# A change to a kernel

A Trainium2 kernel in raw Bass. Each change is traced through the code before it is run; then its result is given, and at the end why.

## The inputs

From the reference program:

~~~python
kernel_name = 'mk_conv_preact_d2_conv_nchw768_r2_ae757d'
~~~

The reference program's inputs, by name, type and shape:

~~~text
x: float32 [8, 384, 32, 32]
L0_conv_w_qkv: float32 [1152, 384]
L0_conv_w_proj: float32 [384, 384]
L0_conv_b_proj: float32 [384]
L1_conv_proj_w: float32 [384, 384, 3, 3]
L1_conv_proj_b: float32 [384]
L1_conv_off_w: float32 [18, 384, 3, 3]
L1_conv_off_b: float32 [18]
L1_conv_mask_w: float32 [9, 384, 3, 3]
L1_conv_mask_b: float32 [9]
L1_conv_gamma: float32 [384]
L1_conv_beta: float32 [384]
~~~

## The kernel

This version passes the check below. Parts that the changes do not touch are left out, as marked.

~~~python
import concourse.bass as bass
from concourse import mybir
from contextlib import ExitStack
import numpy as np
BATCH, CH, HW, PIX = 8, 384, 32, 1024
PART = 128
CT = CH // PART
HEADS, HD = 8, 48
PAIRS = HEADS // 2
HEAD_B = 64
PAIR_ROWS = HEAD_B + HD
QK_COLS = PAIR_ROWS + 1
GN_GROUPS = 32
GN_EPS, BN_EPS = 1e-5, 1e-5
TAPS, KX, KY = 9, 3, 3
MAX_OFF = HW // 4
NEAR_OFF = 3
OFF_CH = 3 * TAPS
LO_ROW, GRID_ROW = 32, 64
ONES_ROW = GRID_ROW + 2 * TAPS
CONV_TILES = PART // LO_ROW
HALF = 512
QT = PIX // PART
TILE_ROWS = HW // QT
VCOL = 2 * HD + 1
SCALE = HD ** -0.5
W_SCALE = 256.0
W_UN = 1.0 / W_SCALE
MAX_ROW, MAX_UNIT = HD, 16.0
P_BUFS, LAG = 4, 3
PAD = HW + 2
STEPS = HEADS * QT
UNITS = 2 * TAPS
BOX_R, BOX_C = 8, 16
BOX_Y, BOX_X = HW // BOX_R, HW // BOX_C
BOXES = BOX_Y * BOX_X
HALF_ROWS = HALF // HW
UNIT_COUNT = 8
START_BANKS = 8
HX_COLS = 400
CONVS = 3 * CT * CT
M_COLS = 1120
def unit(u):
    half, tap = divmod(u, TAPS)
    return (half,) + divmod(tap, KY)
def column_window(u, g, reach):
    kx = unit(u)[1]
    return max(0, BOX_C * g + 1 - kx - reach), min(HW, BOX_C * (g + 1) + 1 - kx + reach)
def row_windows(u, reach):
    half, _, ky = unit(u)
    base = half * HALF_ROWS
    rows = [(r, max(0, BOX_R * r + 1 - ky - reach - base), min(HALF_ROWS, BOX_R * (r + 1) + 1 - ky + reach - base))
            for r in range(BOX_Y)]
    return [(r, lo, hi) for r, lo, hi in rows if lo < hi]
# ... lines 55 to 75 left out
def per_unit(reach):
    return 4 if reach == NEAR_OFF else 8
def ring(reach):
    return 4 if reach == NEAR_OFF else 2
def weight(reach):
    return UNIT_COUNT // per_unit(reach)
def ahead(u, c, reach):
    return divmod(u * per_unit(reach) + c + ring(reach), per_unit(reach))
GROUPS_AT, SHIFT_AT = 18, 20
STATS_AT = {4 + 2 * n: n for n in range(2 * CT)}
NORM_AT = {24: 0, 32: 1, 40: 2}
TRANSPOSE_AT = {38: ("oT", 0, 0), 39: ("oT", 0, 1), 54: ("oT", 1, 0), 55: ("oT", 1, 1), 61: ("oT", 2, 0)}
BIAS_AT = {12: (0,), 13: (1,), 14: (2,)}
Y_AT, Y_STATS_AT = TAPS + 1, TAPS + 2
READERS = {"v": "AD", "qk": "AD", "max": "D", "maxT": "A", "gn": "D", "oT": "AD", "proj": "D", "comb": "AD",
           "pos": "A", "mask": "D", "reach": "D", "hx": "A", "hy": "D"}
QK = [("qk", i, w, h) for i in range(PAIRS) for w in range(2) for h in range(2)]
MAXIMA = [("max", i, n) for i in range(PAIRS) for n in range(4 * QT)]
DRAIN = QK[0:LAG + 1]
GN_FILL = QK[LAG + 1:LAG + 3]
POS_FILL = [("v", n) for n in range(6)]
HX_FILL = [("v", 6), ("v", 7)]
# ... lines 98 to 114 left out
SAMPLE_FILL, CONV_FILL = slot_fills()
LAST_MAX = [u for i in range(2) for u in range(UNITS) if MAXIMA[(i + 1) * 4 * QT - 1] in SAMPLE_FILL[u] + CONV_FILL[u]]
ALONE_AT = {1: 1, LAST_MAX[0]: 2, LAST_MAX[1]: 3}
def beside(u, start):
    fills = CONV_FILL[u] if start else []
    if u + 2 >= UNITS:
        return fills
    return [("pos", u + 2)] + fills[:1] + [("mask", u + 2)] + fills[1:]
def spots(n):
    return ([2, 6] + [13 + 13 * k // max(1, n - 2) for k in range(n - 2)])[:n]
def step_chunks(s, start):
    out = [TRANSPOSE_AT[s]] if s in TRANSPOSE_AT else []
    return out + ([("gn", 0)] if start and s == GROUPS_AT else [])
def with_readers(names):
    return [(n, READERS[n[0]], 1) for n in names]
def start_chunks():
    out = [("gn", 0)] + [("v", n) for n in range(QT)] + QK[0:4]
    maxima = list(MAXIMA)
    for n in range(4, len(QK)):
        out += [QK[n]] + maxima[:3]
        maxima = maxima[3:]
    for name in maxima:
        out.append(name)
    for i in range(PAIRS):
        last = out.index(MAXIMA[4 * QT * (i + 1) - 1])
        out.insert(min(last + 5, len(out)), ("maxT", i))
    return with_readers(out)
def batch_chunks(start):
    out = sum((step_chunks(s, start) for s in range(STEPS)), [])
    out += (DRAIN if start else []) + [("oT", CT - 1, 1)]
    out += [("proj", t, h) for t in range(CT) for h in range(2)]
    out += (GN_FILL[:1] if start else []) + [("gn", 1)] + (GN_FILL[1:] if start else [])
    fill = POS_FILL if start else [None] * len(POS_FILL)
    out += [fill[0], ("comb",), fill[1], fill[2], ("pos", 0), ("mask", 0), fill[3], ("reach",), fill[4], ("pos", 1),
            fill[5], ("mask", 1)]
    return with_readers([n for n in out if n])
# ... lines 151 to 168 left out
START = start_chunks()
BEFORE_TAPS, LAST_BEFORE = batch_chunks(True), batch_chunks(False)
if (len(BEFORE_TAPS) + len(tap_chunks(NEAR_OFF, True))) % 2:
    BEFORE_TAPS = [(("pass", ""), "", 1)] + BEFORE_TAPS
PER_BATCH = BEFORE_TAPS + tap_chunks(NEAR_OFF, True)
def reads(chunks, who):
    return sum(w for _, r, w in chunks if (r != "" if who == "F" else who in r))
class Section:
    def __init__(self, chunks, before, batch=0, banks=2):
        self.banks = banks
        self.chunks, self.follows, self.start = chunks, bool(before), len(before)
        self.index = {n: g for g, (n, _, _) in enumerate(chunks)}
        self.base = {w: batch * reads(PER_BATCH, w) + reads(before, w) for w in "FAD"}
    def at(self, name, who):
        return self.base[who] + reads(self.chunks[:self.index[name] + 1], who)
    def bank(self, name):
        return (self.start + self.index[name]) % self.banks
    def replaced(self, name):
        g = self.index[name] - self.banks
        if g >= 0:
            return [(w, self.base[w] + reads(self.chunks[:g + 1], w)) for w in self.chunks[g][1]]
        return [(w, self.base[w]) for w in "AD"] if self.follows else []
def start_section():
    return Section(START, [], banks=START_BANKS)
def before_taps(b, final=False):
    return Section(LAST_BEFORE if final else BEFORE_TAPS, START, b)
def tap_section(b, reach, final=False):
    return Section(tap_chunks(reach, not final), START + (LAST_BEFORE if final else BEFORE_TAPS), b)
# ... lines 197 to 200 left out
DVE_STEPS = [s for s in range(STEPS) if s % 2 == 0]
POOL_STEPS = [s for s in range(STEPS) if s not in DVE_STEPS]
START_LINKS, BATCH_LINKS = 3, 19
GN_LINKS = 3
PER_M = UNITS * UNIT_COUNT
PER_P = UNITS * CT
PER_HATS, PER_SPLIT_HATS = UNITS, UNITS - 1
BOTH = HEAD_B + OFF_CH
def build(nc, x, wqk, wv, wp, wd, wc, bias_p, bias_c, bias_d, gamma, beta, c16, grid, c32, out, x1_d, y_d):
    fp32, fp16, bf16 = mybir.dt.float32, mybir.dt.float16, mybir.dt.bfloat16
    ALU, ACT, AX = mybir.AluOpType, mybir.ActivationFunctionType, mybir.AxisListType
    ctx = ExitStack()
    with ctx:
        def sb(name, shape, dt):
            return ctx.enter_context(nc.sbuf_tensor(name, shape, dt))
        def sem(name):
            return ctx.enter_context(nc.semaphore(name))
        X1 = sb("X1", [128, CT, PIX], fp32)
        XA = sb("XA", [128, CT, 2, PIX], fp16)
        XB = sb("XB", [128, 2, CT, PIX], fp16)
        XP = sb("XP", [128, 2, CT, PAD, PAD], fp16)
        QK4 = sb("QK4", [128, 4, PAIRS, PIX], fp16)
        QH, QL, KH, KL = [QK4[:, n, :, :] for n in range(4)]
        QZ = sb("QZ", [128, 2, 2, PIX], fp16)
        VS = sb("VS", [128, QT, HEADS, VCOL + 1], fp16)
        P32 = sb("P32", [128, P_BUFS, PIX], fp32)
        PL = sb("PL", [128, P_BUFS, PIX], fp16)
        TAPW = CT * CH
        WALL = sb("WALL", [128, (2 * TAPS + 2) * TAPW], fp16)
        WQK = sb("WQK", [128, 2, CT, 2 * PAIRS, QK_COLS], fp16)
        WP = sb("WP", [128, 2, CT, CH], fp16)
        WC = sb("WC", [128, CT * TAPS, 2 * OFF_CH], fp16)
        SEL = sb("SEL", [128, 2 * TAPS + BOX_Y + BOX_X + 1, 128], fp16)
        C32 = sb("C32", [128, 128 + 128 + HEAD_B + 6], fp32)
        BIAS = sb("BIAS", [128, 4, CT], fp32)
        CBIAS = sb("CBIAS", [128, 2], fp32)
        MXP = sb("MXP", [128, 2, 2 * QT, 2], fp32)
        MX = sb("MX", [128, 2 * QT], fp32)
        MR = sb("MR", [2 * QT, 128], fp16)
        ORS = sb("ORS", [128, QT], fp32)
        ST6 = sb("ST6", [128, 6, 6], fp32)
        MV = sb("MV", [128, 2], fp32)
        GM = sb("GM", [128, 8], fp32)
        BST = sb("BST", [128, CT, 2 * BATCH, 6], fp32)
        BMV = sb("BMV", [128, CT, 2], fp32)
        BSC = sb("BSC", [128, 4, CT], fp32)
        POSS = sb("POSS", [128, PIX], fp16)
        RMX = sb("RMX", [128, 1], fp32)
        FAR = sb("FAR", [1, 2], mybir.dt.int32)
        FMX = sb("FMX", [1, 2], fp32)
        XR = XA[:, :, :, :].rearrange("p t a n -> p (t a n)").bitcast(fp32).rearrange("p (t n) -> p t n", t=CT)
        XN = P32[:, 0:CT, :]
        CV = P32[:, CT, :]
        TV = P32[:, CT, :]
        PHL = P32[:, 0:CT, :].bitcast(fp16).rearrange("p t n -> p (t n)") \
            .rearrange("p (b a t n) -> p b a t n", b=2, a=2, t=CT)
        PLF = PL[:, :, :].rearrange("p a n -> p (a n)")
        HX = PLF[:, 0:8 * HX_COLS].bitcast(fp32).rearrange("p (b g n) -> p b g n", b=2, g=BOX_X)
        H16 = PLF[:, 8 * HX_COLS:8 * HX_COLS + HALF]
        HL = sb("HL", [128, 2, HALF], fp16)
        XT = XB[:, :, :, :].rearrange("p a t n -> p (a t n)").rearrange("p (a j c) -> p a j c", a=2, j=BOXES)
        ON = XP[:, :, :, :, :].rearrange("p a t h w -> p (a t h w)")[:, 0:2 * CT * PIX].bitcast(fp32) \
            .rearrange("p (q c) -> p q c", q=QT)
        YS = XP[:, :, :, :, :].rearrange("p a t h w -> p (a t h w)")[:, 0:2 * CT * PIX].bitcast(fp32) \
# ... lines 265 to 267 left out
        CLIP, MSK = M32[0:BOTH, 0:HALF], M32[0:BOTH, HALF:2 * HALF]
        MHL = sb("MHL", [128, 2, M_COLS], fp16)
        WDH, WDL, WVO = 0, TAPS * TAPW, 2 * TAPS * TAPW
        SELP, SELM, SELY, SELX, ZERO = 0, TAPS, 2 * TAPS, 2 * TAPS + BOX_Y, 2 * TAPS + BOX_Y + BOX_X
        IDENT, GMAT, CMB, COL = C32[:, 0:128], C32[:, 128:256], C32[:, 256:256 + HEAD_B], 256 + HEAD_B
        IS_POS, IS_MASK, NEG_POS, IS_LO, MHALF, MAX_UNITS = [C32[:, COL + n:COL + n + 1] for n in range(6)]
        G = [ctx.enter_context(nc.psum_tensor(f"G{n}", [128, HALF], fp32)) for n in range(2)]
        R6 = ctx.enter_context(nc.psum_tensor("R6", [128, 6, HALF], fp32))
        G += [R6[:, n, :] for n in range(START_BANKS - 2)]
        ST = [R6[:, 2 * n:2 * n + 2, :].rearrange("p a n -> p (a n)") for n in range(2)]
        O = [R6[:, 4 + n, 0:QT * (HD + 1)].rearrange("p (q d) -> p q d", q=QT) for n in range(2)]
# ... lines 279 to 282 left out
        border_zero = sem("border_zero")
        w_high = sem("w_high")
        w_low = sem("w_low")
        x_in = sem("x_in")
# ... lines 287 to 292 left out
        gn_shift = sem("gn_shift")
# ... lines 294 to 296 left out
        xn_ready = sem("xn_ready")
# ... lines 298 to 301 left out
        xph_ready = sem("xph_ready")
        xpl_ready = sem("xpl_ready")
# ... lines 304 to 312 left out
        x1_out = sem("x1_out")
# ... lines 314 to 353 left out
        START_PIECES = CT + 1
# ... lines 355 to 357 left out
        def staged(n, k):
            src, cols, dst = pieces[n]
            s = stage[n % 3][:, 0:cols]
            if len(dst) == 2:
                return s.rearrange("p (m a d) -> p m a d", a=2, d=HD)[:, :, k, :]
            if dst[0][0].shape[1:] != s.shape[1:]:
                return s.rearrange("p (m d) -> p m d", d=OFF_CH)
            return s
        NP = len(pieces)
        QKF = QK4[:, :, :, :].rearrange("p a i n -> p (a i n)")
# ... lines 368 to 370 left out
        XS = len(x_ring)
        FINAL = [BATCH - 1] + list(range(BATCH - 1))
        def YF(k):
            if k % 4 == 0:
                return YS[:, :, :].rearrange("p t n -> p (t n)")
            return WALL[:, (k % 4 - 1) * 2 * CT * PIX:k % 4 * 2 * CT * PIX].bitcast(fp32)
        def XF(k):
            return x_ring[k % XS]
        X1F, YSF = x_ring[0], YS[:, :, :].rearrange("p t n -> p (t n)")
        SELF = SEL[:, :, :].rearrange("p a n -> p (a n)")
        START_NAMES = [n for n, _, _ in START]
        def cols_of(h):
            return slice(h * HALF, (h + 1) * HALF)
        def high_view(s):
            return P32[:, s % P_BUFS, :].bitcast(bf16).rearrange("p (n two) -> p n two", two=2)[:, :, 1]
        def slot(u, c, reach):
            size = M_COLS // ring(reach)
            return (u * per_unit(reach) + c) % ring(reach) * size
        def in_boxes(a):
            return a.rearrange("p (g y x) -> p g y x", g=BOX_X, x=BOX_C)
        def inside(a):
            return a[:, 1:HW + 1, 1:HW + 1].rearrange("p y (g x) -> p g y x", g=BOX_X)
        def tap_sections(eng, b, final):
            near, far = [tap_section(b, reach, final) for reach in (NEAR_OFF, MAX_OFF)]
            near.base = far.base = {w: eng.snap(v) for w, v in near.base.items()}
            return {NEAR_OFF: near, MAX_OFF: far}
        def by_reach(eng, far, taps):
            with eng.If(far < 1):
                taps(NEAR_OFF)
            with eng.Else():
                taps(MAX_OFF)
        block = ctx.enter_context(nc.Block())
        @block.sync
        def _(sp):
            def load_x(b):
                sp.dma_start(X1F, x[bass.ds(b, 1), :, :].rearrange("a p n -> (a p) n")).then_inc(x_in, 16)
            def load_next(b):
                sp.dma_start(XR.rearrange("p t n -> p (t n)"),
                             x[bass.ds(b, 1), :, :].rearrange("a p n -> (a p) n")).then_inc(xa_in, 16)
            def maxima_row(i):
                for hd in range(2):
                    sp.dma_start(QH[hd * HEAD_B + MAX_ROW:hd * HEAD_B + MAX_ROW + 1, i, :],
                                 MR[hd * QT:(hd + 1) * QT, :]).then_inc(maxrow_in, 16)
            def load_piece(n):
                if n >= 3:
                    sp.wait_ge(w_low, n - 2)
                sp.dma_start(stage[n % 3][:, 0:pieces[n][1]], pieces[n][0]).then_inc(stage_in[n % 3], 16)
            for n in range(3):
                load_piece(n)
            load_next(0)
            sp.dma_start(C32[:, :], c32).then_inc(consts_in, 16)
            load_piece(3)
            sp.dma_start(SELF, c16).then_inc(consts_in, 16)
            for n, a in enumerate((bias_p, bias_d, gamma, beta)):
                sp.dma_start(BIAS[:, n, :], a).then_inc(consts_in, 16)
            sp.wait_ge(cleared, 1)
            for r in (0, HEAD_B):
                sp.dma_start(CBIAS[r:r + OFF_CH, 0:1], bias_c).then_inc(consts_in, 16)
            sp.dma_start(POSS[GRID_ROW:ONES_ROW + 1, :], grid[0:2 * TAPS + 1, :]).then_inc(consts_in, 16)
            load_x(0)
            for n in range(START_PIECES, NP):
                load_piece(n)
            def x1_done(b, final):
                sp.wait_ge(dve_read, before_taps(b, final).at(("proj", CT - 1, 1), "D"))
            for i in range(PAIRS):
                sp.wait_ge(act_read, start_section().at(("maxT", i), "A"))
                maxima_row(i)
            if BATCH > 1:
                with sp.Fori(0, BATCH - 1) as b:
                    load_next(b + 1)
                    x1_done(b, False)
                    sp.dma_start(x1_d[bass.ds(b, 1), :, :].rearrange("a p n -> (a p) n"), X1F).then_inc(x1_out, 16)
                    sp.wait_ge(xn_ready, b * 3 + 3)
                    sp.wait_ge(x1_out, b * 16 + 16)
                    load_x(b + 1)
                    for i in range(PAIRS):
                        sp.wait_ge(act_read, tap_section(b, NEAR_OFF).at(("maxT", i), "A"))
                        maxima_row(i)
            x1_done(BATCH - 1, True)
            for k in range(1, min(XS, BATCH)):
                sp.dma_start(XF(k), x1_d[FINAL[k], :, :]).then_inc(xf_in[k % XS], 16)
            sp.wait_ge(y_stats, BATCH)
            if BATCH > 1:
                sp.wait_ge(y_out, BATCH * 16)
            for k in range(1, BATCH):
                if k >= 4:
                    sp.wait_ge(out_done[k % 4], 16 * (k // 4))
                sp.dma_start(YF(k), y_d[FINAL[k], :, :]).then_inc(yf_in[k % 4], 16)
                if k >= XS:
                    sp.wait_ge(added, k - XS + 1)
                    sp.dma_start(XF(k), x1_d[FINAL[k], :, :]).then_inc(xf_in[k % XS], 16)
        @block.gpsimd
        def _(pool):
            XPV = XP[:, :, :, :, :].rearrange("p a t h w -> p (a t) h w")
            def group_rstd(count):
                pool.wait_ge(gn_var, count)
                pool.tensor_tensor(GM[:, 4:5], GM[:, 3:4], MHALF, ALU.pow).then_inc(gn_rstd, 1)
            wqk_cols = WQK[:, :, :, :, :].rearrange("p a t m n -> p (a t m) n")
            pool.memset(wqk_cols[:, :, HD:HEAD_B], 0.0)
# ... lines 470 to 478 left out
            def batch(b, final):
                for s in POOL_STEPS:
                    pool.wait_ge(p_exp, b * STEPS + s + 1)
                    pool.tensor_tensor(PL[:, s % P_BUFS, :], P32[:, s % P_BUFS, :], high_view(s),
                                       ALU.subtract).then_inc(p_low_pool, 1)
                    if not final and s == GROUPS_AT + 1:
                        group_rstd(b * 2 + 2)
                pool.wait_ge(chunk_full, before_taps(b, final).at(("oT", CT - 1, 1), "F"))
                zeros = SEL[:, ZERO, 0:PAD].unsqueeze(1).to_broadcast([128, 2 * CT, PAD])
                pool.tensor_tensor(XPV[:, :, 0, :], zeros, zeros, ALU.add)
                pool.memset(XPV[:, :, PAD - 1, :], 0.0)
                for e in (0, PAD - 1):
                    last = pool.memset(XPV[:, :, 1:HW + 1, e], 0.0)
                last.then_inc(border_zero, 1)
                group_rstd(b * 2 + (2 if final else 3))
                def hat_halves(u, split_0, read_count):
                    v, low = TV[:, cols_of(u % 2)], H16
                    pool.wait_ge(dve_read, read_count)
                    pool.tensor_tensor(low, v, IS_LO.to_broadcast([128, HALF]), ALU.mult).then_inc(hats_scaled, 1)
                    pool.wait_ge(hats_scaled, split_0 + u)
                    pool.tensor_tensor(HL[:, u % 2, :], v, low, ALU.subtract).then_inc(hl_ready, 1)
                pool.wait_ge(reach_known, b + 1)
                pool.tensor_tensor(FMX[:, 1:2], FMX[:, 0:1], FMX[:, 0:1], ALU.add)
# ... lines 502 to 506 left out
                def taps(reach):
                    sec = secs[reach]
                    def split_m(u, c):
                        o, cols = slot(u, c, reach), made(u, reach)[c][4]
                        pool.wait_ge(m_high, m_0 + (u * per_unit(reach) + c + 1) * weight(reach))
                        pool.tensor_tensor(MHL[:, 1, o:o + cols], M32[:, o:o + cols], MHL[:, 0, o:o + cols],
                                           ALU.subtract).then_inc(m_low, weight(reach))
                    for c in range(ring(reach)):
                        split_m(0, c)
# ... lines 516 to 538 left out
        def _(act):
            def chunk(sec, name):
                act.wait_ge(chunk_full, sec.at(name, "F"))
                return G[sec.bank(name)]
            def split_piece(n):
                act.wait_ge(stage_in[n % 3], 16 * (n // 3 + 1))
                for k, (hi, lo) in enumerate(pieces[n][2]):
                    last = act.activation(hi, staged(n, k), ACT.Copy, scale=W_SCALE)
                last.then_inc(w_high, 1)
            def next_halves(t, b):
                if t > 0:
                    act.wait_ge(x_split, b * CT + t)
                act.activation(XF32, XR[:, t, :], ACT.Identity, bias=GM[:, 5:6],
                               scale=GM[:, 4:5]).then_inc(xa_norm, 1)
                act.wait_ge(xa_norm, b * CT + t + 1)
                act.activation(XA[:, t, 0, :], XF32, ACT.Copy).then_inc(xa_high, 1)
            def bias_residual(t):
                act.activation(X1[:, t, :], X1[:, t, :], ACT.Identity, bias=BIAS[:, 0, t:t + 1]).then_inc(x_biased, 1)
            def read_chunk(name, sec, b):
                if name[0] == "v":
                    act.activation(VS[:, name[1], :, HD:2 * HD],
                                   chunk(sec, name)[:, 0:CH].rearrange("p (h d) -> p h d", d=HD),
                                   ACT.Copy, scale=W_UN).then_inc(act_read, 1)
                if name[0] == "qk":
                    _, i, w, h = name
                    ps = chunk(sec, name)
                    if w == 0:
                        act.activation(QH[0:PAIR_ROWS, i, cols_of(h)], ps[0:PAIR_ROWS, :], ACT.Copy,
                                       scale=W_UN).then_inc(act_read, 1)
                    else:
                        act.activation(KH[0:QK_COLS, i, cols_of(h)], ps[0:QK_COLS, :], ACT.Identity,
                                       bias=MAX_UNITS[0:QK_COLS, :], scale=W_UN).then_inc(act_read, 1)
                if name[0] == "oT":
                    act.activation(XB[:, 0, name[1], cols_of(name[2])], chunk(sec, name)[:, :],
                                   ACT.Copy).then_inc(act_read, 1)
                if name[0] == "maxT":
                    ps = chunk(sec, name)
                    if not (isinstance(b, int) and b == 0 and name[1] == 0):
                        act.wait_ge(maxrow_in, b * 32 * PAIRS + 32 * name[1])
                    act.activation(MR[:, :], ps[0:2 * QT, 0:128], ACT.Copy,
                                   scale=-1.0 / MAX_UNIT).then_inc(act_read, 1)
            def heads_alone(sec, i, b):
                if ("max", i - 2, 4 * QT - 1) in sec.index:
                    act.wait_ge(chunk_full, sec.at(("max", i - 2, 4 * QT - 1), "F"))
                if ("qk", i, 0, 1) in sec.index:
                    act.wait_ge(act_read, sec.at(("qk", i, 0, 1), "A"))
                for hd in range(2):
                    rows = slice(hd * HEAD_B, hd * HEAD_B + HD)
                    act.activation(QZ[rows, i % 2, hd, :], QH[rows, i, :], ACT.Copy).then_inc(q_alone, 1)
            act.wait_ge(cleared, 1)
            for n in range(START_PIECES):
                split_piece(n)
            act.wait_ge(consts_in, 16 * 9)
            act.wait_ge(half_bias, 1)
            act.wait_ge(gn_shift, 1)
            for t in range(CT):
                next_halves(t, 0)
# ... lines 596 to 599 left out
            for name in START_NAMES:
                read_chunk(name, sec, 0)
                if name[0] == "qk" and name[1] < 2 and name[2:] == (1, 1):
                    heads_alone(sec, name[1], 0)
                if name[0] == "maxT" and name[1] + 2 < PAIRS:
                    heads_alone(sec, name[1] + 2, 0)
                if name[0] in ("v", "qk") and n < NP:
                    split_piece(n)
                    n += 1
            def batch(b, final):
                sec = before_taps(b, final)
                for s in range(STEPS):
                    act.wait_ge(scores_full, b * STEPS + s + 1)
                    if s >= P_BUFS:
                        act.wait_ge(pv_done, b * STEPS + s - P_BUFS + 1)
                    act.activation(P32[:, s % P_BUFS, :], ST[s % 2], ACT.Exp, scale=SCALE).then_inc(p_exp, 1)
                    for name in step_chunks(s, not final):
                        read_chunk(name, sec, b)
                    if not final and s in NORM_AT:
                        if NORM_AT[s] == 0:
                            act.wait_ge(gn_shift, b * 2 + 2)
                        next_halves(NORM_AT[s], b + 1)
                if not final:
                    for name in DRAIN:
                        read_chunk(name, sec, b + 1)
                read_chunk(("oT", CT - 1, 1), sec, b)
                if not final:
                    read_chunk(GN_FILL[0], sec, b + 1)
                act.wait_ge(gn_shift, b * 2 + (2 if final else 3))
                act.wait_ge(border_zero, b + 1)
                for t in range(CT):
                    act.activation(in_boxes(XN[:, t, :]),
                                   X1[:, t, :].rearrange("p (y g x) -> p g y x", g=BOX_X, x=BOX_C), ACT.Identity,
                                   bias=GM[:, 5:6], scale=GM[:, 4:5]).then_inc(xn_ready, 1)
                    act.wait_ge(xn_ready, b * 3 + t + 1)
                    act.activation(inside(XP[:, 0, t]), in_boxes(XN[:, t, :]), ACT.Copy).then_inc(xph_ready, 1)
                    if t == 0 and not final:
                        read_chunk(GN_FILL[1], sec, b + 1)
                for t in range(CT):
                    act.wait_ge(xt_full, b * CT + t + 1)
                    for k in range(2):
                        act.activation(XT[:, 0, 4 * k:4 * k + 4, t * 128:(t + 1) * 128],
                                       R6[:, t % 2 * 2 + k, :].rearrange("p (j c) -> p j c", j=4),
                                       ACT.Copy).then_inc(xt_high, 1)
                if not final:
                    heads_alone(sec, 0, b + 1)
                for h in range(2):
                    act.wait_ge(conv_full, b * 2 + h + 1)
                    act.activation(CV[:, cols_of(h)], R6[:, 4 + h, :], ACT.Copy).then_inc(conv_read, 1)
                if not final:
                    read_chunk(POS_FILL[0], sec, b + 1)
                act.wait_ge(dve_read, sec.at(("comb",), "D"))
                act.activation(MSK, chunk(sec, ("comb",))[0:BOTH, :], ACT.Tanh, bias=CBIAS[0:BOTH, 1:2],
                               scale=0.5).then_inc(act_read, 1)
                def hats(ps, u, read_count):
                    v = TV[:, cols_of(u % 2)]
                    act.activation(v, ps[:, :], ACT.Abs, bias=NEG_POS).then_inc(act_read, 1)
                    act.wait_ge(act_read, read_count)
                    act.activation(v, v, ACT.Relu, bias=1.0, scale=-1.0).then_inc(hat_ready, 1)
# ... lines 659 to 666 left out
                act.wait_ge(reach_known, b + 1)
                act.activation(GM[0:1, 7:8], FMX[:, 0:1], ACT.Copy)
                far = act.value_load(FAR[0:1, 0:1])
                secs = tap_sections(act, b, final)
                m_0, p_0 = act.snap(b * PER_M), act.snap(b * PER_P)
                hats_0, split_0 = act.snap(b + 1), act.snap(b * PER_SPLIT_HATS)
                def y_out_of_psum(half):
                    act.wait_ge(y_full, b * 2 + half + 1)
                    for t in (0, 2):
                        act.activation(YS[:, t, cols_of(half)], R6[:, CT + t, :], ACT.Identity,
                                       bias=BIAS[:, 1, t:t + 1], scale=W_UN).then_inc(y_act, 1)
                def taps(reach):
                    sec = secs[reach]
                    def x_hats(u, g):
                        x0, x1 = column_window(u, g, reach)
                        cols = HALF_ROWS * (x1 - x0)
                        act.activation(HX[:, u % 2, g, 0:cols], chunk(sec, ("hx", u, g))[:, 0:cols],
                                       ACT.Copy).then_inc(act_read, 1)
                    def m_halves(u, c):
                        o, cols = slot(u, c, reach), made(u, reach)[c][4]
                        n = u * per_unit(reach) + c
                        if n >= ring(reach):
                            act.wait_ge(sampled, m_0 + (n - ring(reach) + 1) * weight(reach))
                        act.wait_ge(dve_read, sec.at(("hy", u, c), "D"))
                        act.activation(MHL[:, 0, o:o + cols], M32[:, o:o + cols],
                                       ACT.Copy).then_inc(m_high, weight(reach))
                    for g in range(BOX_X):
                        x_hats(0, g)
# ... lines 695 to 700 left out
                    for u in range(UNITS):
# ... lines 702 to 710 left out
                        for t in range(CT):
                            act.activation(PHL[:, u % 2, 0, t, :], R6[:, t, :], ACT.Copy).then_inc(p_hi, 1)
                        for name in beside(u, not final):
                            if name[0] == "pos":
# ... lines 715 to 750 left out
        def _(dve):
            chained = [0, 0]
            def chain_from(base):
                chained[:] = [base, 0]
            def link(ins):
                chained[1] += 1
                ins.then_inc(dve_chain, 1)
                dve.wait_ge(dve_chain, chained[0] + chained[1])
            def expect(name, count):
                if chained[1] != count:
                    raise ValueError(f"{name} is {chained[1]}")
            def chunk(sec, name):
                dve.wait_ge(chunk_full, sec.at(name, "F"))
                return G[sec.bank(name)]
            def split_piece(n):
                dve.wait_ge(w_high, n + 1)
                for k, (hi, lo) in enumerate(pieces[n][2]):
                    last = dve.scalar_tensor_tensor(lo, staged(n, k), W_SCALE, hi, ALU.mult, ALU.subtract)
                last.then_inc(w_low, 1)
            def half_stats(n, tile):
                t, h = divmod(n, 2)
                return dve.bn_stats(ST6[:, n, :], tile[:, t, cols_of(h)])
            def partition_stats(last):
                link(last)
                dve.memset(GM[:, 6:7], 0.0)
                link(dve.bn_aggr(MV[:, :], ST6[:, :, :].rearrange("p a s -> p (a s)")))
                dve.scalar_tensor_tensor(MV[:, 1:2], MV[:, 0:1], MV[:, 0:1], MV[:, 1:2],
                                         ALU.mult, ALU.add).then_inc(gn_stats, 1)
            def group_var(name, sec):
                dve.tensor_copy(GM[:, 0:2], chunk(sec, name)[:, 0:2]).then_inc(dve_read, 1)
                dve.wait_ge(dve_read, sec.at(name, "D"))
                link(dve.scalar_tensor_tensor(GM[:, 2:3], GM[:, 0:1], GM[:, 0:1], GM[:, 1:2],
                                              ALU.mult, ALU.subtract))
                dve.tensor_scalar(GM[:, 3:4], GM[:, 2:3], -1.0, GN_EPS, ALU.mult, ALU.add).then_inc(gn_var, 1)
            def group_shift(count):
                dve.wait_ge(gn_rstd, count)
                dve.scalar_tensor_tensor(GM[:, 5:6], GM[:, 0:1], -1.0, GM[:, 4:5],
                                         ALU.mult, ALU.mult).then_inc(gn_shift, 1)
            def next_lower(t, b):
                dve.wait_ge(xa_high, b * CT + t + 1)
                dve.tensor_tensor(XA[:, t, 1, :], XF32, XA[:, t, 0, :], ALU.subtract).then_inc(x_split, 1)
            def read_chunk(name, sec, b):
                if name[0] == "gn":
                    group_var(name, sec)
                if name[0] == "v":
                    ps = chunk(sec, name)
                    dve.wait_ge(act_read, sec.at(name, "A"))
                    dve.scalar_tensor_tensor(VS[:, name[1], :, 0:HD], ps[:, 0:CH].rearrange("p (h d) -> p h d", d=HD),
                                             W_UN, VS[:, name[1], :, HD:2 * HD],
                                             ALU.mult, ALU.subtract).then_inc(dve_read, 1)
                if name[0] == "qk":
                    _, i, w, h = name
                    ps = chunk(sec, name)
                    dve.wait_ge(act_read, sec.at(name, "A"))
                    dve.scalar_tensor_tensor((QL, KL)[w][0:PAIR_ROWS, i, cols_of(h)], ps[0:PAIR_ROWS, :], W_UN,
                                             (QH, KH)[w][0:PAIR_ROWS, i, cols_of(h)],
                                             ALU.mult, ALU.subtract).then_inc(dve_read, 1)
                if name[0] == "oT":
                    _, t, h = name
                    ps = chunk(sec, name)
                    dve.wait_ge(act_read, sec.at(name, "A"))
                    dve.tensor_tensor(XB[:, 1, t, cols_of(h)], ps[:, :], XB[:, 0, t, cols_of(h)],
                                      ALU.subtract).then_inc(dve_read, 1)
                if name[0] == "max":
                    n = name[2]
                    dve.reduce_max(MXP[:, name[1] % 2, n // 2, n % 2:n % 2 + 1], chunk(sec, name)[:, :], AX.X).then_inc(dve_read, 1)
                    if n == 4 * QT - 1:
                        dve.wait_ge(dve_read, sec.at(name, "D"))
                        dve.reduce_max(MX[:, :], MXP[:, name[1] % 2, :, :], AX.X).then_inc(max_ready, 1)
# ... lines 820 to 840 left out
            def batch(b, final):
                chain_from(b * BATCH_LINKS + START_LINKS)
                sec = before_taps(b, final)
                for s in range(STEPS + LAG):
# ... lines 845 to 860 left out
                    if s in DVE_STEPS:
                        dve.wait_ge(p_exp, b * STEPS + s + 1)
                        dve.tensor_tensor(PL[:, s % P_BUFS, :], P32[:, s % P_BUFS, :], high_view(s),
                                          ALU.subtract).then_inc(p_low_dve, 1)
                    if s >= LAG and (s - LAG) % QT == QT - 1:
                        block = (s - LAG) // QT
                        i, h = divmod(block, 2)
# ... lines 868 to 871 left out
                        for hd in range(2):
                            head, rows = 2 * i + hd, slice(hd * 4, hd * 4 + 4)
                            last = dve.tensor_tensor(ON[:, 4 * h:4 * h + 4, head * HD:(head + 1) * HD],
                                                     O[block % 2][:, rows, 0:HD],
                                                     ORS[:, rows].unsqueeze(2).to_broadcast([128, 4, HD]), ALU.mult)
                        last.then_inc(o_norm, 1)
                if not final:
                    for name in DRAIN[LAG:]:
                        read_chunk(name, sec, b + 1)
                read_chunk(("oT", CT - 1, 1), sec, b)
                dve.wait_ge(x_biased, b * 3 + 3)
                for n in range(6):
                    t, h = divmod(n, 2)
                    dve.scalar_tensor_tensor(X1[:, t, cols_of(h)], chunk(sec, ("proj", t, h))[:, :], W_UN,
                                             X1[:, t, cols_of(h)], ALU.mult, ALU.add).then_inc(dve_read, 1)
                    dve.wait_ge(dve_read, sec.at(("proj", t, h), "D"))
                    last = half_stats(n, X1)
                partition_stats(last)
                if not final:
                    read_chunk(GN_FILL[0], sec, b + 1)
                group_var(("gn", 1), sec)
                group_shift(b * 2 + (2 if final else 3))
                for t in range(CT):
                    dve.wait_ge(xph_ready, b * 3 + t + 1)
                    dve.tensor_tensor(inside(XP[:, 1, t]), in_boxes(XN[:, t, :]), inside(XP[:, 0, t]), ALU.subtract).then_inc(xpl_ready, 1)
                    if t == 0 and not final:
                        read_chunk(GN_FILL[1], sec, b + 1)
                for t in range(CT):
                    for k in range(2):
                        dve.wait_ge(xt_high, b * 2 * CT + 2 * t + k + 1)
                        dve.tensor_tensor(XT[:, 1, 4 * k:4 * k + 4, t * 128:(t + 1) * 128],
                                          R6[:, t % 2 * 2 + k, :].rearrange("p (j c) -> p j c", j=4),
                                          XT[:, 0, 4 * k:4 * k + 4, t * 128:(t + 1) * 128],
                                          ALU.subtract).then_inc(xt_low, 1)
                if not final:
                    read_chunk(POS_FILL[0], sec, b + 1)
                dve.tensor_scalar(CLIP, chunk(sec, ("comb",))[0:BOTH, :], CBIAS[0:BOTH, 0:1], -float(MAX_OFF),
                                  ALU.add, ALU.max).then_inc(dve_read, 1)
                dve.wait_ge(dve_read, sec.at(("comb",), "D"))
                link(dve.tensor_scalar(CLIP, CLIP, float(MAX_OFF), IS_POS[0:BOTH, :], ALU.min, ALU.mult))
                if not final:
                    read_chunk(POS_FILL[1], sec, b + 1)
                dve.wait_ge(act_read, sec.at(("comb",), "A"))
                link(dve.scalar_tensor_tensor(CLIP, MSK, IS_MASK[0:BOTH, :], CLIP, ALU.mult, ALU.add))
                def position_halves(h):
                    half, cols = CLIP[h * HEAD_B:h * HEAD_B + OFF_CH, :], cols_of(h)
                    link(dve.tensor_copy(POSS[0:OFF_CH, cols], half))
                    dve.tensor_tensor(POSS[LO_ROW:LO_ROW + OFF_CH, cols], half, POSS[0:OFF_CH, cols],
                                      ALU.subtract).then_inc(pos_ready, 1)
                def mask_hats(ps, u, hat_count):
                    v = TV[:, cols_of(u % 2)]
                    dve.wait_ge(hat_ready, hat_count)
                    dve.tensor_tensor(v, ps[:, :], v, ALU.mult).then_inc(dve_read, 1)
                position_halves(0)
                if not final:
                    read_chunk(POS_FILL[2], sec, b + 1)
# ... lines 928 to 932 left out
                dve.wait_ge(dve_read, sec.at(name, "D"))
                link(dve.tensor_tensor(H16, TV[:, cols_of(0)], IS_LO.to_broadcast([128, HALF]), ALU.mult))
                dve.tensor_tensor(HL[:, 0, :], TV[:, cols_of(0)], H16, ALU.subtract).then_inc(first_hats, 1)
                if not final:
                    read_chunk(POS_FILL[3], sec, b + 1)
                dve.reduce_max(FMX[:, 0:1], chunk(sec, ("reach",))[0:1, 0:128], AX.X).then_inc(dve_read, 1)
                dve.wait_ge(dve_read, sec.at(("reach",), "D"))
                dve.tensor_scalar(FAR[:, 0:1], FMX[:, 0:1], NEAR_OFF - 2.0 ** -6, 0.0,
                                  ALU.is_gt, ALU.add).then_inc(reach_known, 1)
                if not final:
                    for name in POS_FILL[4:6]:
# ... lines 944 to 951 left out
                def y_out_of_psum(half):
                    dve.wait_ge(y_full, b * 2 + half + 1)
                    dve.tensor_scalar(YS[:, 1, cols_of(half)], R6[:, CT + 1, :], W_UN, BIAS[:, 1, 1:2],
                                      ALU.mult, ALU.add).then_inc(y_dve, 1)
                def y_half_stats(half):
                    dve.wait_ge(y_act, b * 4 + 2 * half + 2)
                    dve.wait_ge(y_dve, b * 2 + half + 1)
                    for t in range(CT):
                        last = dve.bn_stats(BST[:, t, bass.ds(b * 2 + half, 1), :].rearrange("p a s -> p (a s)"),
                                            YS[:, t, cols_of(half)])
                    return last
                def taps(reach):
                    sec = secs[reach]
                    def products_of_hats(u, c):
                        g, x0, x1, segs, _ = made(u, reach)[c]
                        n, o = u * per_unit(reach) + c, slot(u, c, reach)
                        if n >= ring(reach):
                            dve.wait_ge(m_low, m_0 + (n - ring(reach) + 1) * weight(reach))
                        ps = chunk(sec, ("hy", u, c))
                        dve.wait_ge(act_read, sec.at(("hx", u, g), "A"))
                        for _, lo, hi, at in segs:
                            cols = (hi - lo) * (x1 - x0)
                            last = dve.tensor_tensor(M32[:, o + at:o + at + cols], ps[:, at:at + cols],
                                                     HX[:, u % 2, g, lo * (x1 - x0):hi * (x1 - x0)], ALU.mult)
                        last.then_inc(dve_read, weight(reach))
# ... lines 977 to 982 left out
                    for u in range(UNITS):
# ... lines 984 to 991 left out
                        for t in range(CT):
                            dve.wait_ge(p_hi, p_0 + (u * CT + t + 1))
                            dve.tensor_tensor(PHL[:, u % 2, 1, t, :], R6[:, t, :], PHL[:, u % 2, 0, t, :],
                                              ALU.subtract).then_inc(p_lo, 1)
                        for name in beside(u, not final):
                            if name[0] == "mask":
# ... lines 998 to 1017 left out
            link(dve.tensor_tensor(BSC[:, 0, :], BMV[:, :, 0], BSC[:, 2, :], ALU.mult))
            dve.tensor_tensor(BSC[:, 3, :], BIAS[:, 3, :], BSC[:, 0, :], ALU.subtract).then_inc(bn_ready, 1)
            for k in range(BATCH):
                if k > 0:
# ... lines 1022 to 1028 left out
        def _(pe):
            def bank(sec, name):
                for w, count in sec.replaced(name):
                    pe.wait_ge(count_of[w], count)
                return G[sec.bank(name)]
            def products(out, operands):
                for n, (l, r) in enumerate(operands):
                    last = pe.matmul(out, l, r, start=(n == 0), stop=(n == len(operands) - 1))
                return last
            def group_mean(name, sec, count):
                pe.wait_ge(gn_stats, count)
                pe.matmul(bank(sec, name)[:, 0:2], GMAT, MV[:, :], start=True, stop=True).then_inc(chunk_full, 1)
# ... lines 1041 to 1089 left out
            def batch(b, final):
# ... lines 1091 to 1152 left out
                def transposed(t):
                    pe.wait_ge(xn_ready, b * 3 + t + 1)
                    if t == 2:
                        pe.wait_ge(xt_low, b * 2 * CT + 2)
                    for j in range(BOXES):
                        last = pe.transpose(R6[:, t % 2 * 2 + j // 4, j % 4 * 128:(j % 4 + 1) * 128],
                                            XN[:, t, j * 128:(j + 1) * 128], IDENT)
                    last.then_inc(xt_full, 1)
# ... lines 1161 to 1186 left out
                def hat_positions(sec, u):
                    half = unit(u)[0]
                    pe.wait_ge(pos_ready, b * 2 + half + 1)
                    pe.matmul(bank(sec, ("pos", u))[:, :], SEL[:, SELP + u % TAPS, :], POSS[:, cols_of(half)],
                              start=True, stop=True).then_inc(chunk_full, 1)
                def hat_masks(sec, u):
                    pe.matmul(bank(sec, ("mask", u))[:, :], SEL[:, SELM + u % TAPS, :], POSS[:, cols_of(unit(u)[0])],
                              start=True, stop=True).then_inc(chunk_full, 1)
# ... lines 1195 to 1216 left out
                    def window(u, rows, x0, x1):
                        return HL[:, u % 2, :].rearrange("p (r c) -> p r c", c=HW)[:, rows, x0:x1]
                    def x_hats(u, g):
                        x0, x1 = column_window(u, g, reach)
                        if g == 0:
                            if u == 0:
                                pe.wait_ge(first_hats, hats_0)
                            else:
                                pe.wait_ge(hl_ready, split_0 + u)
                        pe.matmul(bank(sec, ("hx", u, g))[:, 0:HALF_ROWS * (x1 - x0)], SEL[:, SELX + g, :],
                                  window(u, slice(0, HALF_ROWS), x0, x1), start=True, stop=True).then_inc(chunk_full, 1)
                    def y_hats(u, c):
                        g, x0, x1, segs, _ = made(u, reach)[c]
                        out = bank(sec, ("hy", u, c))
                        for n, (r, lo, hi, at) in enumerate(segs):
                            last = pe.matmul(out[:, at:at + (hi - lo) * (x1 - x0)], SEL[:, SELY + r, :],
                                             window(u, slice(lo, hi), x0, x1), start=(n == 0),
                                             stop=(n == len(segs) - 1), skip_group_check=True)
                        last.then_inc(chunk_full, weight(reach))
                    def sample(u, c, x_part, m_part):
                        g, x0, x1, segs, _ = made(u, reach)[c]
                        o = slot(u, c, reach)
                        for r, lo, hi, at in segs:
                            for t in range(CT):
                                out = R6[:, t, :].rearrange("p (r c) -> p r c", c=HW)[:, lo:hi, x0:x1]
                                last = pe.matmul(out, XT[:, x_part, g * BOX_Y + r, t * 128:(t + 1) * 128],
                                                 MHL[:, m_part, o + at:o + at + (hi - lo) * (x1 - x0)],
                                                 start=(c == 0 and (x_part, m_part) == (0, 0) and at == 0),
                                                 stop=False, skip_group_check=True)
                        return last
# ... lines 1247 to 1355 left out
def kernel(x, L0_conv_w_qkv, L0_conv_w_proj, L0_conv_b_proj, L1_conv_proj_w, L1_conv_proj_b, L1_conv_off_w,
# ... lines 1357 to 1386 left out
    args = [nc.dram_tensor(k, v.shape, mybir.dt.from_np(v.dtype), kind="ExternalInput").ap() for k, v in arrays.items()]
    shape = [BATCH, PART, CT * PIX]
    out = nc.dram_tensor("out", shape, mybir.dt.float32, kind="ExternalOutput").ap()
    x1_d = nc.dram_tensor("x1_scratch", shape, mybir.dt.float32, kind="Internal").ap()
    y_d = nc.dram_tensor("y_scratch", shape, mybir.dt.float32, kind="Internal").ap()
# ... lines 1392 to 1395 left out
~~~

## The check

Each version is built for the chip and then run in the instruction-level simulator with its race detector on. The run must end, and the outputs must be finite and agree with the reference within bounds. A version can fail by a data race, a semaphore race, a deadlock, NaN or inf, wrong values, a read of memory that it has not written, or a refusal by the build. The simulator fills memory that was never written with NaN and refuses most reads of bytes that still belong to an earlier tile.

## Change 1, to the kernel above

~~~diff
--- before.py
+++ after.py
@@ -626,13 +626,10 @@
                 if not final:
                     read_chunk(GN_FILL[0], sec, b + 1)
                 act.wait_ge(gn_shift, b * 2 + (2 if final else 3))
-                act.wait_ge(border_zero, b + 1)
                 for t in range(CT):
                     act.activation(in_boxes(XN[:, t, :]),
                                    X1[:, t, :].rearrange("p (y g x) -> p g y x", g=BOX_X, x=BOX_C), ACT.Identity,
                                    bias=GM[:, 5:6], scale=GM[:, 4:5]).then_inc(xn_ready, 1)
-                    act.wait_ge(xn_ready, b * 3 + t + 1)
-                    act.activation(inside(XP[:, 0, t]), in_boxes(XN[:, t, :]), ACT.Copy).then_inc(xph_ready, 1)
                     if t == 0 and not final:
                         read_chunk(GN_FILL[1], sec, b + 1)
                 for t in range(CT):
@@ -891,18 +888,27 @@
                     read_chunk(GN_FILL[0], sec, b + 1)
                 group_var(("gn", 1), sec)
                 group_shift(b * 2 + (2 if final else 3))
+                dve.wait_ge(border_zero, b + 1)
+                dve.wait_ge(gn_shift, b * 2 + (2 if final else 3))
                 for t in range(CT):
-                    dve.wait_ge(xph_ready, b * 3 + t + 1)
-                    dve.tensor_tensor(inside(XP[:, 1, t]), in_boxes(XN[:, t, :]), inside(XP[:, 0, t]), ALU.subtract).then_inc(xpl_ready, 1)
-                    if t == 0 and not final:
-                        read_chunk(GN_FILL[1], sec, b + 1)
-                for t in range(CT):
+                    dve.tensor_scalar(XP[:, 0, t, 1:HW + 1, 1:HW + 1], X1[:, t, :].rearrange("p (y x) -> p y x", x=HW),
+                                      GM[:, 4:5], GM[:, 5:6], ALU.mult, ALU.add).then_inc(xph_ready, 1)
+                if not final:
+                    read_chunk(GN_FILL[1], sec, b + 1)
+                def transposed_lower(t):
                     for k in range(2):
                         dve.wait_ge(xt_high, b * 2 * CT + 2 * t + k + 1)
                         dve.tensor_tensor(XT[:, 1, 4 * k:4 * k + 4, t * 128:(t + 1) * 128],
                                           R6[:, t % 2 * 2 + k, :].rearrange("p (j c) -> p j c", j=4),
                                           XT[:, 0, 4 * k:4 * k + 4, t * 128:(t + 1) * 128],
                                           ALU.subtract).then_inc(xt_low, 1)
+                for t in range(2):
+                    transposed_lower(t)
+                for t in range(CT):
+                    dve.wait_ge(xn_ready, b * 3 + t + 1)
+                    dve.wait_ge(xph_ready, b * 3 + t + 1)
+                    dve.tensor_tensor(inside(XP[:, 1, t]), in_boxes(XN[:, t, :]), inside(XP[:, 0, t]), ALU.subtract).then_inc(xpl_ready, 1)
+                transposed_lower(2)
                 if not final:
                     read_chunk(POS_FILL[0], sec, b + 1)
                 dve.tensor_scalar(CLIP, chunk(sec, ("comb",))[0:BOTH, :], CBIAS[0:BOTH, 0:1], -float(MAX_OFF),
~~~

### Trace

1. The diff, in order.
 - ACT, `batch`: `act.wait_ge(border_zero, b + 1)` goes. The self-wait on `xn_ready` and the copy XN to `inside(XP[:, 0, t])` with its `xph_ready` increment go. XN writes and `xn_ready` increments stay.
 - DVE, after `group_shift`: new waits on `border_zero` and `gn_shift`, then three `tensor_scalar` reading X1, GM[:, 4:5] and GM[:, 5:6], writing the inside of XP[:, 0, t] and incrementing `xph_ready`.
 - DVE: `read_chunk(GN_FILL[1], ...)` now follows all three.
 - DVE: XT lower halves for t = 0 and 1 (R6 banks 0-3, `xt_high`, `xt_low`) come before the three XP low subtractions (`xpl_ready`), and t = 2 after them, through `transposed_lower`.

2. Does ACT write XN too early without `border_zero`? XN is P32 slots 0..2, last used by steps 60, 61 and 62 (60 % 4 = 0 and so on). DVE subtracts 60 and 62, Pool 61. ACT has passed `read_chunk(("oT", CT - 1, 1), ...)` and `act.wait_ge(gn_shift, ...)`. DVE's increment of `gn_shift` follows its own step 60 and 62 reads, and it waits on `gn_rstd`, which Pool increments after its odd steps. The PE reads of the same slots precede the O results that DVE normalised earlier. The `gn_shift` wait closes this.

3. Can the border writes or ON collide with the new XP writes? ON shares bytes with XP. Pool waits for `chunk_full` at `("oT", CT - 1, 1)`, so the transposes of ON have finished, then zeroes the edges and increments `border_zero`. DVE waits for b + 1 before writing rows and columns 1..32. Readers of XP gated by `xph_ready` inherit the border order from DVE instead of from ACT. Closed by `dve.wait_ge(border_zero, b + 1)`.

4. Are the scalars in place? GM[:, 4:5] comes from Pool and is ordered by `gn_rstd` in `group_shift`. GM[:, 5:6] is a DVE write read at once by DVE. The Trainium skill's VectorE page warns that a per-partition scalar written by the previous DVE op is read stale without a semaphore. Here `dve.wait_ge(gn_shift, b * 2 + 3)` (or + 2 when final) stands between them, at the same count ACT uses.

5. Shapes, legality, value. XP[:, 0, t, 1:33, 1:33] is [128, 32, 32]; X1[:, t, :] viewed as (y x) is [128, 32, 32]. Both are SBUF, and fp32 in with fp16 out is an ordinary cast. The old path went through boxes on both sides and placed pixel (y, x) at the same (y+1, x+1). The op is X1 * rstd + shift, ACT's formula. A last-bit difference moves the high half slightly, but low = XN - high restores the sum. The values hold.

6. `xph_ready` counts: three increments per batch, to b*3+3, now by DVE. The waits `b * 3 + t + 1` before the subtraction therefore order DVE's own writes. `xn_ready` waits cover XN from ACT. For b = 0, t = 2: both need 3, and both reach 3.

7. Can the new DVE order stall? `transposed_lower(0)` needs `xt_high` 1 and 2 at b = 0, from ACT after `xt_full` 1, from PE after `xn_ready` 1. `transposed_lower(1)` needs 3 and 4, from `xt_full` 2. `transposed(2)` on PE needs `xt_low` 2, which the first call gives. `xpl_ready` then follows, and `transposed_lower(2)` needs `xt_full` 3. Whether PE waits for `xpl_ready` before transposing t = 1 is in the left-out lines (convolve, batch). The printed waits form no cycle.

8. Late reading of `GN_FILL[1]`: its chunk replaces the one two earlier, `GN_FILL[0]`, which DVE has read. `("comb",)` replaces `GN_FILL[1]` and waits for both readers, which come later on each queue without dependence on comb. Closed.

9. X1 has a new reader. Who writes X1 next? On SP, inside the loop:
 `sp.wait_ge(xn_ready, b * 3 + 3)`
 `sp.wait_ge(x1_out, b * 16 + 16)`
 `load_x(b + 1)`
 and `load_x` does `sp.dma_start(X1F, x[...])`. X1F is `x_ring[0]`, whose definition is left out. Yet the same X1F is what SP stores to x1_d after `x1_done`, which waits on the DVE writes of `X1[:, t, cols_of(h)]` in the proj chunks, and no other printed load fills the residual. So X1F is X1.

10. Do those waits cover DVE's new reads? Take b = 0. `xn_ready` reaches 3 when ACT has finished its three XN activations. ACT needed `gn_shift` 3 for that, incremented by DVE before the `tensor_scalar` reads, plus the `GN_FILL[1]` chunk. `x1_out` is SP's own store, begun after the last proj read. `x1_done` waits on `dve_read` at `("proj", 2, 1)`, also earlier. None of the three is incremented after a new X1 read.

11. Could ACT's path depend on `xph_ready` by another route? Between `gn_shift` and the third `xn_ready` ACT waits only for `chunk_full` of `GN_FILL[1]`. By `replaced`, its bank waits on the reads of `GN_FILL[0]`, which DVE makes before `group_var`. Even an unseen PE wait on the first `xph_ready` would not cover t = 1 and t = 2 unless it asked for all three.

12. How did the old order cover this? DVE's last touches of X1 were the proj adds and `half_stats`, both before `gn_stats`, hence before `gn_shift`, ACT and `xn_ready`. The XP high half came from XN, so X1 was free at `xn_ready`. The new read of X1 sits on a different engine from the one whose count frees the buffer. DVE also waits for `border_zero`, which no wait of SP names. Middle trip b = 3: SP waits for `xn_ready` 12 and `x1_out` 64, and the `xph_ready` increments 10..12 are again not consulted. In the final batch no `load_x` follows; the b = 0 trip already suffices.

13. Weighing. The XP writes, GM scalars, chunk counts and XN reuse close. The PE order is partly unseen, a small deadlock risk. The firm finding is DVE's `tensor_scalar` read of X1[:, t, :] against SP's DMA of batch b + 1 into the same bytes, with no semaphore between them, present from the first loop trip whatever the timing. The forecast is a data race on X1.

Verdict before the run: it fails with a data race (chance of passing: 6 in 100).

### Result

The version failed with a data race.

~~~text
RaceCondition: Single-core race (core 0)
WRITE(X1) without proper synchronization with prior op READ(X1) which is DVE instruction #294, but this WRITE is only synchronized with DVE instructions through #293. The current op is SDMA packets on HWDGE queue of SP (qSPDynamicHW) engines 0,1,2,3,4,5,6,7,8,9,10,11,12,13,14,15 (#36 on engine 0).
Prior Instruction I-7510 : DVE TensorScalarPtr wait:S[gn_shift]>=R[DVE_tmp_7504] out=[dt.float16@XP_set+35:[[6936, 128], [34, 32], [1, 32]]] in=[dt.float32@X1_set:[[3072, 128], [1, 1024]], dt.float32@GM_set+4:[[8, 128], [1, 1]], dt.float32@GM_set+5:[[8, 128], [1, 1]]] op0=AluOpType.mult reverse0=False op1=AluOpType.add reverse1=False apply_transpose=False is_tensor_scalar_addr=False is_scalar_tensor_tensor=False is_tensor_tensor_scan=False negate_second_output=False  update:S[xph_ready]++1
Current Instruction I-135 :  SP DMACopy wait:S[x1_out]>=R[SP_tmp_132] out=[dt.float32@X1_set:[[3072, 128], [1, 3072]], R64[SP_bcreg0_lo:SP_bcreg0_hi]] in=[dt.float32@x_set:R[SP_tmp_112][[3072, 128], [1, 3072]], R64[SP_bcreg0_lo:SP_bcreg0_hi]] queue=qSPDynamicHW mode=Copy oob_is_err=True cce_op=AluOpType.bypass single_packet=False ant_dge_precooked=True  update:S[x_in]+=16
~~~

## Trying a fix

Steps 9 to 13 found this fault. DVE instruction #294, the `TensorScalarPtr` that reads `X1_set` and increments `xph_ready`, is unordered against SP's `DMACopy` into `X1_set`, from `load_x(b + 1)`; SP is synchronized only through #293. A repair must make SP wait for all three reads.

~~~diff
--- before.py
+++ after.py
@@ -442,4 +442,5 @@
                     sp.dma_start(x1_d[bass.ds(b, 1), :, :].rearrange("a p n -> (a p) n"), X1F).then_inc(x1_out, 16)
                     sp.wait_ge(xn_ready, b * 3 + 3)
+                    sp.wait_ge(xph_ready, b * 3 + 3)
                     sp.wait_ge(x1_out, b * 16 + 16)
                     load_x(b + 1)
~~~

Each new X1 read increments `xph_ready` on completion, so b * 3 + 3 covers all three before the load; `xn_ready` still covers ACT. The next batch's increments need `x_biased`, likely fed by this load, and follow the counted ones on DVE. No step before them needs the new load, so SP should not stall. The remaining risk is the left-out PE order: an `xpl_ready` wait before a transpose would deadlock. That weighs less than the closed race. Chance of passing: 84 in 100.

The patched version passed the check.

The run confirms that the added SP wait closes the race and that the changed order neither stalls nor spoils values in the simulator; the patched version was not run on a chip. The patch cures the fault and keeps the whole change. Compared with change 1 alone, `load_x(b + 1)` now also waits behind DVE's third `tensor_scalar`. It already waited behind `border_zero`: before change 1 through ACT and `xn_ready`, and in change 1 through `gn_rstd`, `gn_shift` and `xn_ready`. The try says too broadly that an `xpl_ready` wait before a transpose would deadlock: a wait for this batch's count would do so before the transposes of t = 0 or t = 1, but not before those of t = 2, since the three subtractions need only the first two. That `x_biased` depends on this load was a guess at left-out lines, marked "likely".

## Why change 1 failed

The rule comes from the code and the message: the semaphores that free a buffer for a DMA's write must cover every compute engine's read of it. Before the change DVE's last uses of X1 preceded `gn_stats`, so `xn_ready` was enough. The Trainium skill's overview calls unsynchronised concurrent access a real hazard. On a chip the DMA could therefore replace X1 under a late DVE read. How often that would occur is not run.

The trace in hindsight. The forecast was right. Steps 9, 10 and 12 decided it. The message settles the doubt in step 9 whether X1F is X1, which rested on the left-out `x_ring` definition.

Step 7's doubt about an unseen PE wait is settled for the simulator: the patched version has the same DVE order and passed, so that order does not deadlock there. Step 11's allowance for unseen PE waits is answered by "only synchronized with DVE instructions through #293".

To carry over. When a change adds a read of a buffer, as here where an operation moves to another engine and takes a different source, find the next writer of that buffer. Check that its waits, directly or through other engines, order it after the completion of every new read, and not merely after the engine that used to be last.
